# Causal attention over context and tokens, followed by an expert-routed feed-forward layer

A Trainium2 kernel in raw Bass, and a series of changes to it. Each change is traced through the code, then its result is given.

The `JOBS` list runs projections and transposes through eight PSUM banks: the tensor engine fills a bank and raises `proj_ready`, and the scalar engine copies it out. Each `q` or `k` result is cut into three bf16 parts in `piece` by the scalar, vector and GpSimd engines in turn, chained by `hi_done`, `lo_done`, `mid_done` and `low_done`, and the sync queue stores them to DRAM and stages them back as `q_st` and `k_st`. Eight head groups then go through six steps each: `scores` into one of three `st_ps` slots, exponentials into `pbuf`, masks on all steps but the first, and `values` into `o_ps`, with a row shift only when a computed bound exceeds a limit, by default derived from `SAFE`. After that the tokens are projected, routed to experts and sent through the feed-forward tiles. Each engine has its own instruction stream, and counted semaphores alone order one engine against another.

## The inputs

The reference program's inputs, by name, type and shape:

~~~text
x: float32 [2, 1024, 256]
ctx_1024: float32 [2, 154, 256]
L0_xattn_Wq: float32 [256, 256]
L0_xattn_Wkv: float32 [256, 512]
L0_xattn_Wout: float32 [256, 256]
L0_xattn_bout: float32 [256]
L0_ffn_Wg: float32 [256, 8]
L0_ffn_W1: float32 [8, 256, 512]
L0_ffn_W2: float32 [8, 512, 256]
~~~

## The kernel

This version passes the check below. Parts that the changes do not touch are left out, as marked.

~~~python
from contextlib import ExitStack
import concourse.bass as bass
from concourse import mybir
F32 = mybir.dt.float32
BF16 = mybir.dt.bfloat16
I32 = mybir.dt.int32
U32 = mybir.dt.uint32
U16 = mybir.dt.uint16
ALU = mybir.AluOpType
ACT = mybir.ActivationFunctionType
AX = mybir.AxisListType
P = 128
NB = 2
S = 1024
M = 154
D = 256
KT = D // P
H = 16
HD = D // H
NG = 4
GH = H // NG
J = M + S
JT = -(-J // P)
JP = JT * P
QT = S // P
T = NB * S
TT = T // P
E = 8
F = 512
FT = F // P
CAP = T // E
NS = (T + E * (P - 1)) // P + 1
SCALE = float(HD) ** -0.5
EPS = 1e-5
NPROD = 6
QPART = [0, 0, 1, 1, 0, 2]
KPART = [0, 1, 0, 1, 2, 0]
LAG = 7
NPIECES = 10
NREM = 3
XW = 2 * D
RING = 4
NST = 3
NS = -(-NS // RING) * RING
NS_MOST = (T // P + E // 2) // RING * RING
NOWHERE = 1 << 20
KROWS = NPROD * HD
SROWS = KROWS + 2
VC = 32
SAFE = 70.0
NEG = -1.0e30
def first_query(t):
    return max(0, t * P - M)
STEP_TILES = [[0], [5, 6], [4, 7], [3, 8, 9], [1], [2]]
assert sorted(sum(STEP_TILES, [])) == list(range(JT))
STEPS = []
for _tiles in STEP_TILES:
    _col = first_query(_tiles[0]) if len(_tiles) == 1 else 0
    STEPS.append([])
# ... lines 60 to 63 left out
NSTEP = len(STEPS)
assert NSTEP * GH % NST == 0
def max_pieces(qt):
    width, out = M + P * (qt + 1), []
    while width > 0:
        n = min(512, width)
        out.append((width - n, n))
        width -= n
    return out[::-1]
NPIECE = sum(len(max_pieces(qt)) for qt in range(QT))
def split_at_bank(c0, c1):
    out = []
    while c0 < c1:
        c = min(c1, (c0 // 512 + 1) * 512)
        out.append((c0, c))
        c0 = c
    return out
def halves(pieces):
    cut = min(range(1, len(pieces)), key=lambda i: abs(sum(p[2] - p[1] for p in pieces[:i]) - sum(p[2] - p[1] for p in pieces[i:])))
    return pieces[:cut], pieces[cut:]
VALUE_PIECES = [halves(sorted(((t, a, z, c0 - q0) for (t, q0, c0) in step for (a, z) in split_at_bank(q0, S)),
                              key=lambda p: -p[1])) for step in STEPS]
def xattn_ffn(nc, x, ctx, Wq, Wkv, Wout, bout, Wg, W1, W2, out, rows_d, qd, kd, force_shift=False):
    es = ExitStack()
    with es:
        def sb(name, shape, dt=F32):
            return es.enter_context(nc.sbuf_tensor(name, shape, dt))
        def sem(name):
            return es.enter_context(nc.semaphore(name))
# ... lines 93 to 96 left out
        VN = NB * JT * D
        v_all = wts[:, E * KT * F + E * FT * D - VN:].rearrange("p (b t n) -> p b t n", b=NB, t=JT)
        E_EARLY = (E * FT * D - VN) // (FT * D)
# ... lines 100 to 159 left out
        ps = es.enter_context(nc.psum_tensor("ps", [P, 4096], F32))
        def bank(i):
            return ps[:, 512 * i:512 * i + 512]
# ... lines 163 to 240 left out
        fx_ready = sem("fx_ready")
        fx_done = sem("fx_done")
        fh_ready = sem("fh_ready")
        fg_done = sem("fg_done")
        fw_done = sem("fw_done")
        fy_ready = sem("fy_ready")
        fy_done = sem("fy_done")
        def jobs_of(b):
            q = [[("q", b, m, n0, 512) for n0 in range(0, S, 512)] for m in range(KT)]
            k = [[("k", b, m, n0, min(512, J - n0)) for n0 in range(0, J, 512)] for m in range(KT)]
            v = [("v", b, t) for t in range(0, JT, 2)]
            flip = [[("t", b, q4, c) for c in range(KT)] for q4 in range(2)]
            jobs = [("c", b)] + flip[0] + [q[0][0], v[0], k[0][0], v[1]] + flip[1]
            if b == 0:
                return jobs + [q[0][1], k[0][1], k[0][2], q[1][0], v[2], q[1][1], v[3], k[1][0], v[4], k[1][1], k[1][2]]
            return (jobs + [("n", 0), q[0][1], k[0][1], k[0][2], q[1][0], v[2], q[1][1], k[1][0], k[1][1], k[1][2], v[3], v[4]]
                    + [("n", 1)])
        JOBS = jobs_of(0) + jobs_of(1)
        NBK = 8
        def job_bank(jn):
            return bank((jn - len(JOBS)) % NBK)
        def flipped(b, end):
            return b * (1 + 2 * KT) + 1 + (KT * (min(end - M - 1, S - 1) // 512 + 1) if end > M else 0)
        QK = [n for n, j in enumerate(JOBS) if j[0] in "qk"]
        TR = [n for n, j in enumerate(JOBS) if j[0] in "tc"]
        VJ = [n for n, j in enumerate(JOBS) if j[0] == "v"]
        PER_HALF = 5
        PER_B = PER_HALF * KT
        def n2_col(i):
            kind, b, m, n0, w = JOBS[QK[i]]
            return b * PER_B + m * PER_HALF + n0 // 512 + (0 if kind == "q" else S // 512)
        assert sorted(n2_col(i) for i in range(len(QK))) == list(range(len(QK)))
        def stores(slot, n):
            return len([i for i in range(n) if i % NPIECES == slot])
        work_at = [0]
        def work(n):
            a = mid[:, work_at[0]:work_at[0] + n]
            work_at[0] += n
            assert work_at[0] <= NB * NG * S
            return a
# ... lines 281 to 291 left out
        TE = TT * E
        route = [[v_st[i][:, :, :, :].rearrange("p t h c -> p (t h c)"), 0] for i in range(2)]
        def rwork(i, n):
            buf, at = route[i]
            route[i][1] += n
            assert route[i][1] <= JT * GH * VC
            return buf[:, at:at + n]
# ... lines 299 to 335 left out
        LOW = 14
        SHIFTS = [list(range(14, -1, -2)), list(range(LOW - 2, -1, -2))]
        ROUNDS = len(SHIFTS[0]) + len(SHIFTS[1])
# ... lines 339 to 349 left out
        def xt2_bank(t):
            return 0 if t + LAG >= TT + 2 and t % 2 else 6
        blk = es.enter_context(nc.Block())
        @blk.sync
        def _(sp):
            xr = x.rearrange("b (t p) d -> p (b t) d", p=P)
            n = TT // 4
            for i in range(4):
                sp.dma_start(xres[:, i * n:(i + 1) * n, :], xr[:, i * n:(i + 1) * n, :]).then_inc(x_in[i], 16)
                if i == 1:
                    sp.dma_start(wq_sb[:, :, :], Wq.rearrange("(k p) n -> p k n", p=P)).then_inc(w_in, 16)
                    sp.dma_start(wkv_sb[:, :, :], Wkv.rearrange("(k p) n -> p k n", p=P)).then_inc(w_in, 16)
            sp.dma_start(wout_sb[:, :, :], Wout.rearrange("(k p) n -> p k n", p=P)).then_inc(w2_small, 16)
            sp.dma_start(wg_sb[:, :, :], Wg.rearrange("(k p) n -> p k n", p=P)).then_inc(w2_small, 16)
            sp.dma_start(bias[:, :], bout.partition_broadcast(P)).then_inc(bias_in, 16)
            def store_pieces(i0, i1):
                for i in range(i0, i1):
                    kind, b, m, n0, w = JOBS[QK[i]]
                    sp.wait_ge(mid_done, i + 1)
                    sp.wait_ge(low_done, i + 1)
                    dst = (qd if kind == "q" else kd)[b, m, :, :, n0:n0 + w]
                    sp.dma_start(dst.rearrange("c p n -> p c n"), piece[:, i % NPIECES, :, 0:w]).then_inc(qk_out[i % NPIECES], 16)
            def stage(pa, b, m):
                for c in range(NPROD):
                    for st, src, part, w in ((q_st, qd, QPART, S), (k_st, kd, KPART, J)):
                        sp.dma_start(st[pa][c:KROWS:NPROD, :, 0:w],
                                     src[bass.ds(b, 1), bass.ds(m, 1), part[c], GH * HD * pa:GH * HD * (pa + 1), :]
                                     .rearrange("b m (r d) n -> d (b m r) n", d=HD)).then_inc(qk_in[pa], 16)
            def weights(es, which, dst, src, landed, k):
                for e in es:
                    sp.dma_start(dst[:, e * which:(e + 1) * which].rearrange("p (k n) -> p k n", k=k),
                                 src[e].rearrange("(k p) n -> p k n", p=P)).then_inc(landed, 16)
            def first_weights(es):
                weights(es, KT * F, w1_sb, W1, w1_in, KT)
            def second_weights(es):
                weights(es, FT * D, w2_sb, W2, w2_in, FT)
            store_pieces(0, PER_HALF)
            for i in range(NPIECES):
                sp.wait_ge(qk_out[i], 16 * stores(i, PER_HALF))
            stage(0, 0, 0)
            store_pieces(PER_HALF, PER_B)
            stage(1, 0, 0)
            store_pieces(PER_B, 2 * PER_B)
            for i in range(NPIECES):
                sp.wait_ge(qk_out[i], 16 * stores(i, 2 * PER_B))
            def shift_rows(pa, g0):
                sp.wait_ge(flag_done, g0 // (2 * KT) + 1)
                fl = sp.value_load(flag[0:1, bass.ds(g0 // (2 * KT), 1)], min_val=0, max_val=1)
                with sp.If(fl > 0):
                    sp.wait_ge(shT_ask[pa], g0 // 2 + 1)
                    for r in range(GH):
                        sp.dma_start(q_st[pa][KROWS:SROWS, r, :], shiftT[2 * r:2 * r + 2, :]).then_inc(sh_in[pa], 16)
            sp.wait_ge(lo_done, len(QK))
            shift_rows(0, 0)
            first_weights(range(0, 3))
            for it in range(NG - 1):
                shift_rows(1, it * 2 + 1)
                sp.wait_ge(pv_done, it * (2 * NSTEP) + NSTEP + 2)
                stage(0, (it + 1) // 2, (it + 1) % 2)
                if it < 2:
# ... lines 410 to 412 left out
                shift_rows(0, it * 2 + 2)
                sp.wait_ge(pv_done, it * (2 * NSTEP) + 2 * NSTEP + 2)
                stage(1, (it + 1) // 2, (it + 1) % 2)
            shift_rows(1, 2 * NG - 1)
            sp.wait_ge(v_in, 2 * NG)
            second_weights(range(E_EARLY, E))
            for c in range(TT // 4):
                sp.wait_ge(xn2_done, 4 * c + 4)
                sp.dma_start(rows_d.rearrange("(t p) n -> p t n", p=P)[:, 4 * c:4 * c + 4, :],
                             rows[:, 4 * c:4 * c + 4, :]).then_inc(rows_sent, 16)
            for u in range(RING):
                sp.wait_ge(sent[u], 16 * (NS_MOST // RING))
            sp.wait_ge(texp_done, 2)
            fl = sp.value_load(more[0:1, 0:1], min_val=0, max_val=1)
            with sp.If(fl > 0):
                for u in range(RING):
                    sp.wait_ge(sent[u], 16 * (NS // RING))
        @blk.gpsimd
        def _(pool):
            nc.gpsimd.memset(ones_b[:, :], 1.0).then_inc(ones_made, 1)
            nc.gpsimd.memset(zeros_b[:, :], 0.0).then_inc(ones_made, 1)
            nc.gpsimd.memset(ident[:, :], 0.0).then_inc(ident_made, 1)
            pool.wait_ge(ident_made, 1)
            nc.gpsimd.affine_select(out=ident[:, :], in_=ident[:, :], compare_op=ALU.not_equal, fill=1.0,
                                    base=0, pattern=[[-1, P]], channel_multiplier=1).then_inc(ident_made, 1)
            nc.gpsimd.iota(icol, pattern=[[1, P]], base=0, channel_multiplier=0).then_inc(iota_made, 1)
            nc.gpsimd.iota(irow[:, :], pattern=[[0, 1]], base=0, channel_multiplier=1).then_inc(iota_made, 1)
            nc.gpsimd.iota(jint[:, :], pattern=[[1, 4]], base=0, channel_multiplier=0).then_inc(iota_made, 1)
            nc.gpsimd.iota(tok[:, :], pattern=[[P, TT]], base=1, channel_multiplier=1).then_inc(iota_made, 1)
            nc.gpsimd.iota(slot_no[:, :], pattern=[[P, NS]], base=NOWHERE, channel_multiplier=1).then_inc(iota_made, 1)
            made = 0
            for i in range(2):
                nc.gpsimd.memset(v_st[i][:, :, :, :], 0.0).then_inc(st_made, 1)
                nc.gpsimd.memset(k_st[i][0:KROWS, :, J:JP].bitcast(F32), 0.0).then_inc(st_made, 1)
                made += 2
            pool.wait_ge(st_made, made)
            for i in range(2):
                nc.gpsimd.memset(v_st[i][:, 0:JT - 1, :, HD:HD + 1], 1.0).then_inc(st_made, 1)
                made += 1
            pool.wait_ge(st_made, made)
            for i in range(2):
                nc.gpsimd.memset(v_st[i][0:J - (JT - 1) * P, JT - 1, :, HD:HD + 1], 1.0).then_inc(st_made, 1)
                made += 1
            pool.wait_ge(st_made, made)
            nc.gpsimd.memset(tri[:, :], 0.0).then_inc(tri_made, 1)
            pool.wait_ge(tri_made, 1)
            nc.gpsimd.affine_select(out=tri[:, :], in_=tri[:, :], compare_op=ALU.is_ge, fill=NEG,
                                    base=0, pattern=[[-1, P]], channel_multiplier=1).then_inc(tri_made, 1)
            nc.gpsimd.memset(zero1[:, :], 0).then_inc(tri_made, 1)
            def load_v(pa, b, m):
                g = 2 * m + pa
                nc.gpsimd.tensor_copy(v_st[pa][:, :, :, 0:HD],
                                      v_all[:, bass.ds(b, 1), :, bass.ds(g * (GH * HD), GH * HD)]
                                      .rearrange("p b t (h c) -> p (b t) h c", h=GH)).then_inc(v_in, 1)
            for i in range(len(QK)):
                w = JOBS[QK[i]][4]
                if i == PER_B + 1:
                    pool.wait_ge(vcopy_done, len(VJ) // 2)
                    for pa in range(2):
                        load_v(pa, 0, 0)
                pool.wait_ge(mid_done, i + 1)
                nc.gpsimd.tensor_tensor(piece[:, i % NPIECES, 2, 0:w], rem[:, i % NREM, 0:w],
                                        piece[:, i % NPIECES, 1, 0:w], ALU.subtract).then_inc(low_done, 1)
            pool.wait_ge(bias_in, 16)
            pool.wait_ge(xn_done, TT)
            for t in range(TT):
                nc.gpsimd.tensor_tensor(xres[:, t, :], xres[:, t, :], bias, ALU.add).then_inc(biased, 1)
            pool.wait_ge(vcopy_done, len(VJ))
            with pool.Fori(0, NG - 1) as it:
                for pa in range(2):
                    pool.wait_ge(pv_done, it * (2 * NSTEP) + NSTEP * (pa + 1) + 2)
                    load_v(pa, (it + 1) // 2, (it + 1) % 2)
            pool.wait_ge(idx_done, 2)
            pool.wait_ge(rows_sent, 16 * (TT // 4))
            pool.wait_ge(ot_ready, TT)
            def take(u, k, at):
                nc.gpsimd.tensor_tensor(take_ix[u][:, :], slot_tok[:, bass.ds(k, 1)], zero1[:, :], ALU.add).then_inc(took, 1)
                pool.wait_ge(took, at)
                pool.sem_inc(index_there, 1)
                pool.indirect_dma_start(xs_sb[u], None, rows_d[:, :], bass.IndirectOffsetOnAxis(take_ix[u][:, :], 0),
                                        bounds_check=T - 1, oob_is_err=False).then_inc(xs_in[u], 16)
            out_rows = out.rearrange("b s d -> (b s) d")
            def give(u, k, at):
                pool.wait_ge(fy_done, k + 1 + 2)
                nc.gpsimd.tensor_tensor(give_ix[u][:, :], slot_tok[:, bass.ds(k, 1)], zero1[:, :], ALU.add).then_inc(took, 1)
                pool.wait_ge(took, at)
                pool.sem_inc(index_there, 1)
                pool.indirect_dma_start(out_rows, bass.IndirectOffsetOnAxis(give_ix[u][:, :], 0), y_sb[u], None,
                                        bounds_check=T - 1, oob_is_err=False).then_inc(sent[u], 16)
# ... lines 502 to 522 left out
                        take(u, it * RING + u, it * (2 * RING) + u + 1)
                    for u in range(RING):
                        pool.wait_ge(sent[u], it * 16)
                        give(u, it * RING + u, it * (2 * RING) + RING + u + 1)
        @blk.scalar
        def _(act):
            def root(c):
                act.wait_ge(ve_done, c + 1)
                nc.scalar.activation(rstd[:, 4 * c:4 * c + 4], ve[:, 4 * c:4 * c + 4], ACT.Sqrt).then_inc(sqrt_done, 1)
            act.dma_start(ctx_sb[:, :, 0, :], ctx[:, 0:P, :].rearrange("b p d -> p b d")).then_inc(ctx_in, 16)
            act.dma_start(ctx_sb[0:M - P, :, 1, :], ctx[:, P:M, :].rearrange("b p d -> p b d")).then_inc(ctx_in, 16)
            act.wait_ge(ones_made, 2)
            for i in range(2):
                act.dma_start(k_st[i][KROWS:SROWS, :, :].rearrange("p h n -> p (h n)").rearrange("p (a n) -> p a n", n=P),
                              ones_b[0:SROWS - KROWS, None, :].broadcast_to([SROWS - KROWS, GH * JP // P, P])).then_inc(ones_rows, 16)
                act.dma_start(q_st[i][KROWS:SROWS, :, :].rearrange("p h n -> p (h n)").rearrange("p (a n) -> p a n", n=P),
                              zeros_b[0:SROWS - KROWS, None, :].broadcast_to([SROWS - KROWS, GH * S // P, P])).then_inc(ones_rows, 16)
            root(0)
            nqk = nt = 0
            part_due = None
            def middle(i):
                w = JOBS[QK[i]][4]
                act.wait_ge(hi_done, i + 1)
                if i >= NREM:
                    act.wait_ge(norm_done, i - NREM + 1)
                nc.scalar.activation(sq[:, i % NREM, 0:w], piece[:, i % NPIECES, 0, 0:w], ACT.Square).then_inc(sq_done, 1)
                act.wait_ge(lo_done, i + 1)
                nc.scalar.copy(piece[:, i % NPIECES, 1, 0:w], rem[:, i % NREM, 0:w]).then_inc(mid_done, 1)
            for jn, job in enumerate(JOBS):
                if job[0] == "n":
                    continue
                act.wait_ge(proj_ready, jn + 1)
                bk, b = job_bank(jn), job[1]
                if job[0] == "t":
                    q4, k = job[2], job[3]
                    nc.scalar.copy(xcT[:, b, k, M + 512 * q4:M + 512 * q4 + 512], bk).then_inc(tr_done, 1)
                    nt += 1
                    if nt == KT:
                        root(1)
                elif job[0] == "c":
                    nc.scalar.copy(xcT[:, b, :, 0:M], bk[:, 0:KT * M].rearrange("p (k n) -> p k n", k=KT)).then_inc(tr_done, 1)
                elif job[0] == "v":
                    nc.scalar.copy(v_all[:, b, job[2]:job[2] + 2, :], bk.rearrange("p (t n) -> p t n", t=2)).then_inc(vcopy_done, 1)
                else:
                    w, sl = job[4], nqk % NPIECES
                    if nqk >= NPIECES:
                        act.wait_ge(qk_out[sl], 16 * (nqk // NPIECES))
                    nc.scalar.copy(piece[:, sl, 0, 0:w], bk[:, 0:w]).then_inc(hi_done, 1)
                if part_due is not None:
                    middle(part_due)
                    part_due = None
                if job[0] in "qk":
                    part_due = nqk
                    nqk += 1
                    if nqk == 3:
                        root(2)
                    if nqk == 6:
                        root(3)
                        nc.scalar.activation(warm[:, :], rstd[0:1, 0:1], ACT.Exp)
            assert part_due is None
            def exps(g0):
                for s in range(NSTEP):
                    c0 = STEPS[s][0][2]
                    c1 = STEPS[s][-1][2] + S - STEPS[s][-1][1]
                    for r in range(GH):
                        act.wait_ge(st_ready, (g0 * NSTEP + s) * GH + r + 1)
                        if r == 0:
                            act.wait_ge(pv_done, g0 * NSTEP + s + 1)
                        nc.scalar.activation(pbuf[:, s % 2, r, c0:c1], st_ps[(s * GH + r) % NST][:, c0:c1], ACT.Exp,
                                             scale=SCALE).then_inc(exp_done, 1)
            with act.Fori(0, NG) as it:
                for pa in range(2):
                    exps(it * 2 + pa)
            for t in range(TT + LAG + 1):
                if t >= 1 and t <= TT:
                    act.wait_ge(ont_ready, t)
                    if t >= 3:
                        act.wait_ge(wo_ready, t - 2)
                    nc.scalar.copy(onT_sb[:, (t - 1) % 2, :], bank(2 + (t - 1) % 2)[:, 0:D]).then_inc(ont_done, 1)
                if t >= 2 and (t - 2) % 4 == 3 and t - 2 < TT:
                    c = (t - 2) // 4
                    act.wait_ge(ve2_done, c + 1)
                    nc.scalar.activation(rstd[:, 4 * c:4 * c + 4], ve[:, 4 * c:4 * c + 4], ACT.Sqrt).then_inc(sqrt2_done, 1)
                u = t - LAG
                if 0 <= u < TT:
# ... lines 608 to 618 left out
            def ffn_w(pa, k):
                e = act.value_load(r_texp[0:1, bass.ds(k, 1)], min_val=0, max_val=E - 1)
                act.wait_ge(fh_ready, k + 1)
                nc.scalar.copy(w1c_sb[pa], w1_sb[:, bass.ds(e * (KT * F), KT * F)]).then_inc(fw_done, 1)
            def ffn_x(pa, k):
                act.wait_ge(fx_ready, k + 1)
                act.wait_ge(fh_ready, k + 1)
                nc.scalar.copy(xT_sb[pa], bank(pa)[:, 0:D]).then_inc(fx_done, 1)
            def ffn_h(pa, k):
                act.wait_ge(fh_ready, k + 1 + 2)
                act.wait_ge(fy_ready, k + 1)
                nc.scalar.activation(hT_sb[pa], bank(2 + pa), ACT.Gelu).then_inc(fg_done, 1)
            def tiles(k, last):
                for u in range(RING):
                    nxt = u < RING - 1 or not last
                    if nxt:
                        ffn_w((u + 1) % 2, k + u + 1)
                    ffn_h(u % 2, k + u)
                    if nxt:
                        ffn_x((u + 1) % 2, k + u + 1)
# ... lines 639 to 650 left out
        def _(pe):
            pe.sem_inc(exp_done, NST)
            pe.sem_inc(pv_done, 2)
            pe.sem_inc(fh_ready, 2)
            pe.sem_inc(fy_ready, 2)
            def free_bank(jn):
                if jn in VJ:
                    pe.wait_ge(vcopy_done, VJ.index(jn) + 1)
                elif jn in TR:
                    pe.wait_ge(tr_done, TR.index(jn) + 1)
                elif jn in QK:
                    pe.wait_ge(lo_done, QK.index(jn) + 1)
                else:
                    pe.wait_ge(flag_done, JOBS[jn][1] + 1)
            for jn, job in enumerate(JOBS):
                b, bk = job[1], job_bank(jn)
                if jn >= NBK:
                    free_bank(jn - NBK)
                if job[0] == "t":
                    q4, k = job[2], job[3]
                    for i in range(4):
                        pe.wait_ge(xn_done, b * QT + 4 * q4 + i + 1)
                        last = nc.tensor.transpose(bk[:, i * P:(i + 1) * P],
                                                   xn[:, b * QT + 4 * q4 + i, k * P:(k + 1) * P], ident[:, :])
                elif job[0] == "c":
                    pe.wait_ge(ident_made, 2)
# ... lines 677 to 706 left out
                last.then_inc(proj_ready, 1)
            for jn in range(len(JOBS) - NBK, len(JOBS) - 2):
                free_bank(jn)
            pe.wait_ge(low_done, len(QK))
            pe.wait_ge(ones_rows, 16 * 4)
            def scores(pa, s, r, g0):
                pe.wait_ge(exp_done, (g0 * NSTEP + s) * GH + r + 1)
                for (t, q0, c0) in STEPS[s]:
                    for (a, z) in split_at_bank(c0, c0 + S - q0):
                        last = nc.tensor.matmul(st_ps[(s * GH + r) % NST][:, a:z], k_st[pa][:, r, t * P:(t + 1) * P],
                                                q_st[pa][:, r, q0 + a - c0:q0 + z - c0], start=True, stop=True)
                last.then_inc(st_ready, 1)
            def values(pa, s, g0, half):
                pieces = VALUE_PIECES[s][half]
                if s == 0:
                    for jn in range(len(JOBS) - 2, len(JOBS)):
                        free_bank(jn)
                    pe.wait_ge(o_free, g0 + 1)
                    pe.wait_ge(v_in, g0 + 1)
                    pe.wait_ge(exp_done, (g0 * NSTEP + s) * GH + GH + NST)
                else:
                    pe.wait_ge(mask_done, g0 * ((NSTEP - 1) * GH) + s * GH)
                for (t, a, z, dc) in pieces:
                    for r in range(GH):
                        last = nc.tensor.matmul(o_ps[32 * r:32 * r + 32, a:z], v_st[pa][:, t, r, :],
                                                pbuf[:, s % 2, r, a + dc:z + dc],
                                                start=(t == 0), stop=(t == STEP_TILES[-1][-1]), skip_group_check=True)
                if half == 1:
                    last.then_inc(pv_done, 1)
            def maxima(pa, g0):
                pe.wait_ge(exp_done, g0 * (NSTEP * GH) + NST)
                i = 0
                for r in range(GH):
# ... lines 740 to 756 left out
                pe.wait_ge(sh_in[pa], g0 // 2 * (16 * GH) + 16 * GH)
            def values_before(half, pa, s, g0, before_g):
                if s > 0:
                    values(pa, s - 1, g0, half)
                elif before_g is not None:
                    values(1 - pa, NSTEP - 1, before_g, half)
            def group(pa, g0, before_g=None):
                pe.wait_ge(qk_in[pa], g0 // 2 * (16 * 2 * NPROD) + 16 * 2 * NPROD)
                pe.wait_ge(flag_done, g0 // (2 * KT) + 1)
                fl = pe.value_load(flag[0:1, bass.ds(g0 // (2 * KT), 1)], min_val=0, max_val=1)
                with pe.If(fl > 0):
                    maxima(pa, g0)
                for s in range(NSTEP):
                    for r in range(NST):
                        scores(pa, s, r, g0)
                    for half in range(2):
                        values_before(half, pa, s, g0, before_g)
                    for r in range(NST, GH):
                        scores(pa, s, r, g0)
# ... lines 776 to 780 left out
            for half in range(2):
                values(1, NSTEP - 1, 2 * NG - 1, half)
            pe.wait_ge(o_free, 2 * NG + 1)
            pe.wait_ge(w2_small, 32)
            def rows_out(t):
                if t >= 2:
                    pe.wait_ge(on_done, t - 1)
                for g in range(NG):
                    last = nc.tensor.transpose(bank(t % 2)[:, g * P:(g + 1) * P],
                                               oT[:, t // QT, g, (t % QT) * P:(t % QT + 1) * P], ident[:, :])
                last.then_inc(ot_ready, 1)
            def back(t):
                pe.wait_ge(on_done, t + 1)
                if t >= 2:
                    pe.wait_ge(ont_done, t - 1)
                for k in range(KT):
                    last = nc.tensor.transpose(bank(2 + t % 2)[:, k * P:(k + 1) * P], on_sb[:, t % 2, k * P:(k + 1) * P], ident[:, :])
                last.then_inc(ont_ready, 1)
            def wout(t):
                pe.wait_ge(ont_done, t + 1)
                if t >= 2:
                    pe.wait_ge(x1_done, t - 1)
                for k in range(KT):
                    last = nc.tensor.matmul(bank(4 + t % 2)[:, 0:D], onT_sb[:, t % 2, k * P:(k + 1) * P], wout_sb[:, k, :],
                                            start=(k == 0), stop=(k == KT - 1))
                last.then_inc(wo_ready, 1)
# ... lines 807 to 814 left out
            def logits(t):
                pe.wait_ge(xt2_done, t + 1)
                for k in range(KT):
                    last = nc.tensor.matmul(bank(7)[:, t * E:(t + 1) * E], xt2_sb[:, t % 2, k * P:(k + 1) * P], wg_sb[:, k, :],
                                            start=(k == 0), stop=(k == KT - 1))
                last.then_inc(lg_ready, 1)
# ... lines 821 to 831 left out
            def keep_running(n):
                for _ in range(n):
                    nc.tensor.matmul(bank(4)[:, 0:P], ones_b[:, :], same_e[:, :], start=True, stop=True)
            pe.wait_ge(probs_done, 1)
            nc.tensor.transpose(bank(0)[:, 0:P], r_probs, ident[:, :]).then_inc(pt_ready, 1)
            for i in range(ROUNDS):
                pe.wait_ge(cnt_done, i + 1)
                nc.tensor.matmul(bank(1)[:, 0:3], same_e[:, :], cnt_b[:, 0:3], start=True, stop=True).then_inc(tot_ready, 1)
            pe.wait_ge(cnt_done, ROUNDS + 1)
            nc.tensor.matmul(bank(1)[:, 0:1], same_e[:, :], cnt_b[:, 0:1], start=True, stop=True)
            nc.tensor.matmul(bank(2)[:, 0:1], prev_e[:, :], cnt_b[:, 1:2], start=True, stop=True).then_inc(tot_ready, 1)
            pe.wait_ge(sel_done, 1)
            nc.tensor.transpose(bank(0)[:, 0:P], r_sel, ident[:, :]).then_inc(selT_ready, 1)
# ... lines 845 to 852 left out
            def ffn_xt(u, k, nth):
                pa = u % 2
                pe.wait_ge(xs_in[u], nth)
                pe.wait_ge(fx_done, k + 1)
                for kk in range(KT):
                    last = nc.tensor.transpose(bank(pa)[:, kk * P:(kk + 1) * P], xs_sb[u][:, kk * P:(kk + 1) * P], ident[:, :])
                last.then_inc(fx_ready, 1)
# ... lines 860 to 880 left out
            def first(k, nth):
                ffn_xt(0, k, nth)
                ffn_w1(0, k)
                ffn_xt(1, k + 1, nth)
            def tiles(k, nth, last):
                for u in range(RING):
                    if u + 1 < RING or not last:
                        ffn_w1((u + 1) % 2, k + u + 1)
                    if u + 2 < RING or not last:
                        ffn_xt((u + 2) % RING, k + u + 2, nth if u + 2 < RING else nth + 16)
                    ffn_w2(u % 2, k + u)
# ... lines 892 to 901 left out
        def _(v):
            steps = [0]
            def seq(ins):
                steps[0] += 1
                ins.then_inc(dve_step, 1)
                v.wait_ge(dve_step, steps[0])
            v.sem_inc(o_free, 1)
            v.sem_inc(fy_done, 2)
            for pa in range(2):
                v.sem_inc(mx_done[pa], 2)
            nc.vector.memset(xcT[:, :, :, J:JP], 0.0).then_inc(pad_done, 1)
            def statistics(t, src):
                seq(nc.vector.bn_stats(stats[:, t, :], src))
                nc.vector.bn_aggr(mv[:, t, :], stats[:, t, :]).then_inc(dve_step, 1)
                steps[0] += 1
            def variances(c, done):
                v.wait_ge(dve_step, steps[0])
                nc.vector.tensor_scalar_add(ve[:, 4 * c:4 * c + 4], mv[:, 4 * c:4 * c + 4, 1], EPS).then_inc(done, 1)
# ... lines 920 to 940 left out
            def rows_in(c):
                normalise(c, sqrt_done, lambda t: xres[:, t, :], lambda t: xn[:, t, :], xn_done)
# ... lines 943 to 955 left out
            def head_constants():
                v.wait_ge(iota_made, 5)
                v.wait_ge(ident_made, 2)
                nc.vector.tensor_copy(ident_b[:, :], ident[:, :]).then_inc(pad_done, 1)
                indices(ALU.logical_shift_right, 4)
                nc.vector.tensor_scalar(heads[:, :], fcol[:, :], frow[:, 0:1], None, ALU.is_equal).then_inc(heads_made, 1)
                v.wait_ge(heads_made, 1)
            def expert_constants():
                indices(ALU.bitwise_and, E - 1)
                seq(nc.vector.tensor_scalar(same_e[:, :], fcol[:, :], frow[:, 0:1], None, ALU.is_equal))
                indices(ALU.logical_shift_right, 3)
                seq(nc.vector.tensor_scalar(prev_e[:, :], fcol[:, :], frow[:, 0:1], None, ALU.is_gt))
                seq(nc.vector.tensor_tensor(prev_e[:, :], prev_e[:, :], same_e[:, :], ALU.mult))
            def order_constants():
                indices(None, 0)
                seq(nc.vector.tensor_scalar(before[:, :], fcol[:, :], frow[:, 0:1], None, ALU.is_gt))
                seq(nc.vector.tensor_scalar(seen[:, :], fcol[:, :], frow[:, 0:1], None, ALU.is_ge))
            def digit_constants():
                for i, sh in enumerate(SHIFTS[0] + SHIFTS[1]):
                    nc.vector.tensor_scalar(digit[:, i, :], jint[:, :], float(1 << sh), None, ALU.mult).then_inc(dve_step, 1)
                    steps[0] += 1
                v.wait_ge(dve_step, steps[0])
            def bound(b):
                v.wait_ge(norm_done, PER_B * (b + 1))
                for m in range(KT):
                    o = b * PER_B + m * PER_HALF
                    for c, (a, z) in enumerate([(o, o + 2), (o + 2, o + PER_HALF)]):
                        nc.vector.reduce_max(bpeak[:, b, m, c:c + 1], n2[:, a:z], AX.X).then_inc(bound_done, 1)
            def set_flag(b):
                jn = JOBS.index(("n", b))
                v.wait_ge(proj_ready, jn + 1)
                limit = (SAFE / SCALE) ** 2 if not force_shift else -1.0
                seq(nc.vector.tensor_copy(bsum, job_bank(jn)[0:1, 0:KT * P]))
                seq(nc.vector.tensor_tensor(bsum, bsum, job_bank(jn)[0:1, KT * P:2 * KT * P], ALU.mult))
                seq(nc.vector.reduce_max(bnd[0:1, 0:1], bsum, AX.X))
                nc.vector.tensor_scalar(flag[0:1, b:b + 1], bnd[0:1, 0:1], limit, None, ALU.is_gt).then_inc(flag_done, 1)
            DURING = {1: [lambda: stats_in(2)], 2: [lambda: rows_in(2)], 4: [lambda: stats_in(3)], 5: [lambda: rows_in(3)],
                      7: [head_constants], PER_B - 1: [lambda: bound(0)], PER_B + 2: [lambda: set_flag(0)],
                      PER_B + 3: [expert_constants], PER_B + 5: [order_constants], PER_B + 6: [digit_constants]}
            for i in range(len(QK)):
                kind, b, m, n0, w = JOBS[QK[i]]
                v.wait_ge(hi_done, i + 1)
                if i >= NREM:
                    v.wait_ge(low_done, i - NREM + 1)
                nc.vector.tensor_tensor(rem[:, i % NREM, 0:w], job_bank(QK[i])[:, 0:w],
                                        piece[:, i % NPIECES, 0, 0:w], ALU.subtract).then_inc(lo_done, 1)
                v.wait_ge(sq_done, i + 1)
                nc.vector.reduce_max(n2[:, n2_col(i):n2_col(i) + 1], sq[:, i % NREM, 0:w], AX.X).then_inc(norm_done, 1)
                for extra in DURING.get(i, []):
                    extra()
            bound(1)
            set_flag(1)
            def take_maxima(pa, g0):
                i = 0
                for r in range(GH):
                    for qt in range(QT):
                        for j, (c0, w) in enumerate(max_pieces(qt)):
                            v.wait_ge(mx_ready[pa], (g0 // 2) * (GH * NPIECE) + i + 1)
                            nc.vector.reduce_max(mx[:, r, qt, j:j + 1], st_ps[0][:, 512 * (i % 2):512 * (i % 2) + w],
                                                 AX.X).then_inc(mx_done[pa], 1)
                            i += 1
                v.wait_ge(mx_done[pa], (g0 // 2) * (GH * NPIECE) + GH * NPIECE + 2)
                hi = shift[:, :, :, 0].rearrange("p q h -> p h q")
                nc.vector.tensor_reduce(mrow, mx, AX.X, ALU.max, negate=True).then_inc(sh_done[pa], 1)
                v.wait_ge(sh_done[pa], g0 // 2 * 3 + 1)
                nc.vector.tensor_copy(hi, mrow[:, :, :]).then_inc(sh_done[pa], 1)
                v.wait_ge(sh_done[pa], g0 // 2 * 3 + 2)
                nc.vector.tensor_tensor(shift[:, :, :, 1].rearrange("p q h -> p h q"), mrow[:, :, :], hi,
                                        ALU.subtract).then_inc(sh_done[pa], 1)
                v.wait_ge(shT_ready[pa], g0 // 2 + 1)
                nc.vector.tensor_copy(shiftT[:, :], st_ps[0][0:2 * GH, 0:512].bitcast(BF16)).then_inc(shT_ask[pa], 1)
            def masks(g0):
                for s in range(1, NSTEP):
                    for r in range(GH):
                        v.wait_ge(exp_done, (g0 * NSTEP + s) * GH + r + 1 + NST)
                        for (t, q0, c0) in STEPS[s]:
                            w = min(P, S - q0)
                            off = 0
                            if t == 1:
                                w, off = 2 * P - M, M - P
                            a = pbuf[:, s % 2, r, c0:c0 + w]
                            last = nc.vector.scalar_tensor_tensor(a, a, 3.0e38, seen[:, off:off + w], ALU.min, ALU.mult)
                        last.then_inc(mask_done, 1)
            def take_outputs(pa, g0):
                v.wait_ge(biased, TT)
                v.wait_ge(pv_done, g0 * NSTEP + NSTEP + 2)
                nc.vector.tensor_copy(
                    oT[:, bass.ds(g0 // (2 * KT), 1), bass.ds(g0 % (2 * KT), 1), :].rearrange("p b g n -> p (b g n)"),
                    o_ps).then_inc(o_free, 1)
            def group(pa, g0, before_g=None):
                fl = v.value_load(flag[0:1, bass.ds(g0 // (2 * KT), 1)], min_val=0, max_val=1)
                with v.If(fl > 0):
                    take_maxima(pa, g0)
                if before_g is not None:
                    take_outputs(1 - pa, before_g)
                masks(g0)
            seq(nc.vector.memset(mx, -3.0e38))
            v.wait_ge(flag_done, 2)
            group(0, 0)
            with v.Fori(0, NG - 1) as it:
                group(1, it * 2 + 1, it * 2)
                group(0, it * 2 + 2, it * 2 + 1)
            group(1, 2 * NG - 1, 2 * NG - 2)
            take_outputs(1, 2 * NG - 1)
            def normalise_heads(t):
                v.wait_ge(ot_ready, t + 1)
                src = bank(t % 2).rearrange("p (g c) -> p g c", c=32)
                if t >= 2:
                    v.wait_ge(ont_ready, t - 1)
                seq(nc.vector.reciprocal(rec[:, t % 2, :], src[:, :, HD]))
                nc.vector.tensor_tensor(on_sb[:, t % 2, :].rearrange("p (h c) -> p h c", c=HD), src[:, :, 0:HD],
                                        rec[:, t % 2, :, None].broadcast_to([P, H, HD]), ALU.mult).then_inc(on_done, 1)
            for t in range(TT + 2):
                if t < TT:
# ... lines 1070 to 1093 left out
            seq(nc.vector.reduce_max(r_max, lg, AX.X))
            nc.vector.tensor_tensor(pr, lg, r_max[:, :, None].broadcast_to([P, TT, E]), ALU.subtract).then_inc(lsub_done, 1)
            v.wait_ge(lexp_done, 1)
            seq(nc.vector.reduce_sum(r_max, pr, AX.X))
            seq(nc.vector.reciprocal(r_max, r_max))
            nc.vector.tensor_tensor(pr, pr, r_max[:, :, None].broadcast_to([P, TT, E]), ALU.mult).then_inc(probs_done, 1)
            v.wait_ge(pt_ready, 1)
            seq(nc.vector.tensor_copy(r_PT, bank(0)[:, 0:P]))
# ... lines 1102 to 1197 left out
            def ffn_y(u, k, nth, left):
                v.wait_ge(fy_ready, k + 1 + 2)
                v.wait_ge(xs_in[u], nth)
                if left is not None:
                    v.wait_ge(sent[u], left)
                nc.vector.scalar_tensor_tensor(y_sb[u], bank(6 + u % 2)[:, 0:D], slot_gate[:, bass.ds(k, 1)], xs_sb[u][:, D:XW],
                                               ALU.mult, ALU.add).then_inc(fy_done, 1)
# ... lines 1205 to 1215 left out
_INS = ["x", "ctx_1024", "L0_xattn_Wq", "L0_xattn_Wkv", "L0_xattn_Wout", "L0_xattn_bout",
        "L0_ffn_Wg", "L0_ffn_W1", "L0_ffn_W2"]
_OUTS = [((NB, S, D), "float32")]
_SCRATCH = [("token_rows", (T, XW), F32),
            ("q_cut", (NB, KT, 3, P, S), BF16),
            ("k_cut", (NB, KT, 3, P, J), BF16)]
def kernel(**inputs):
# ... lines 1223 to 1227 left out
    for name in _INS:
        a = _np.ascontiguousarray(inputs[name])
        arrays[f"in_{name}"] = a
        args.append(nc.dram_tensor(f"in_{name}", a.shape, mybir.dt.from_np(a.dtype), kind="ExternalInput").ap())
    for i, (shape, dtype) in enumerate(_OUTS):
        args.append(nc.dram_tensor(f"out_{i}", shape, mybir.dt.from_np(_np.dtype(dtype)), kind="ExternalOutput").ap())
    for name, shape, dtype in _SCRATCH:
        args.append(nc.dram_tensor(name, shape, dtype, kind="Internal").ap())
# ... lines 1236 to 1239 left out
~~~

## The check

Each version is built for the chip and then run in the instruction-level simulator with its race detector on. The run must end, and the outputs must be finite and agree with the reference within bounds. A version can fail by a data race (a PSUM bank conflict among them), a semaphore race, a deadlock, NaN or inf, wrong values, a read of memory that it has not written, or a refusal by the build. The simulator fills memory that was never written with NaN and refuses most reads of bytes that still belong to an earlier tile.

## Change 1, to the kernel above

~~~diff
--- before.py
+++ after.py
@@ -47,7 +47,7 @@
 KROWS = NPROD * HD
 SROWS = KROWS + 2
 VC = 32
-SAFE = 70.0
+SAFE = 60.0
 NEG = -1.0e30
 def first_query(t):
     return max(0, t * P - M)
@@ -542,10 +542,6 @@
             part_due = None
             def middle(i):
                 w = JOBS[QK[i]][4]
-                act.wait_ge(hi_done, i + 1)
-                if i >= NREM:
-                    act.wait_ge(norm_done, i - NREM + 1)
-                nc.scalar.activation(sq[:, i % NREM, 0:w], piece[:, i % NPIECES, 0, 0:w], ACT.Square).then_inc(sq_done, 1)
                 act.wait_ge(lo_done, i + 1)
                 nc.scalar.copy(piece[:, i % NPIECES, 1, 0:w], rem[:, i % NREM, 0:w]).then_inc(mid_done, 1)
             for jn, job in enumerate(JOBS):
@@ -568,6 +564,9 @@
                     if nqk >= NPIECES:
                         act.wait_ge(qk_out[sl], 16 * (nqk // NPIECES))
                     nc.scalar.copy(piece[:, sl, 0, 0:w], bk[:, 0:w]).then_inc(hi_done, 1)
+                    if nqk >= NREM:
+                        act.wait_ge(norm_done, nqk - NREM + 1)
+                    nc.scalar.activation(sq[:, nqk % NREM, 0:w], bk[:, 0:w], ACT.Square).then_inc(sq_done, 1)
                 if part_due is not None:
                     middle(part_due)
                     part_due = None
@@ -660,6 +659,7 @@
                     pe.wait_ge(tr_done, TR.index(jn) + 1)
                 elif jn in QK:
                     pe.wait_ge(lo_done, QK.index(jn) + 1)
+                    pe.wait_ge(sq_done, QK.index(jn) + 1)
                 else:
                     pe.wait_ge(flag_done, JOBS[jn][1] + 1)
             for jn, job in enumerate(JOBS):
~~~

The change lowers `SAFE` to 60, moves the `Square` out of `middle` so that it reads the projection bank right after the `hi_done` copy, and makes the tensor engine wait on `sq_done` in `free_bank`. Two things are to be checked: whether every read of a bank is properly ordered against its other accesses, and whether the earlier `norm_done` wait can always be met.

Job 3 is the first `q` projection, and `job_bank(3)` is `bank((3 - 42) % 8)`, bank 1. The scalar engine copies it into `piece`, raising `hi_done` to 1, and the new `Square` then reads the same `bk[:, 0:w]`. The vector engine passes `v.wait_ge(hi_done, i + 1)` on the copy's count and reads `job_bank(QK[i])[:, 0:w]` in its subtraction. Its `sq_done` wait stands after that subtraction, and the new line in `free_bank` holds only the tensor engine.

So nothing orders the `Square` against the subtraction. The Trainium skill's page on PSUM states that two engines on one bank and quadrant at the same time collide, reads against reads included, and that colliding reads mostly get wrong data.

The moved `norm_done` wait asks for vector iteration `nqk - 3`. That needs `hi_done` and `sq_done` up to `nqk - 2`, raised by scalar instructions already issued, and `low_done` up to `nqk - 5`, whose `middle` calls also stand earlier. That wait can be met; the first projection's two reads of bank 1 are the race.

Verdict: it fails with a data race.

Result: the version failed with a data race.

~~~text
PsumBankConflict: PSUM bank conflict (core 0): DVE READ(ps) and the earlier Activation READ(ps) both use PSUM bank 1, partitions 0-31, and nothing orders them: the earlier instruction is Activation instruction #13 and engine DVE is only synchronized with Activation instructions through #12. Two engines may not access one 2048-byte PSUM bank within the same 32-partition quadrant at the same time, reads included and whether or not their bytes overlap (here partitions 0-127 on Activation and 0-127 on DVE): the bank is one single-ported RAM per partition and the hardware does not arbitrate. On trn2 the NEFF runs to completion and NRT reports TRAINIUM_NC_ERROR_TYPE_PSUM_COLLISION (NRT_EXEC_COMPLETED_WITH_ERR, code 1004), a colliding read can return corrupted data and a colliding Activation or DVE write is mostly dropped; measured for every pairing of a PE write, an Activation read or write and a DVE read or write in one block, clean across quadrants and across banks. Order the two with a semaphore wait, or put them on different banks. (neuron-cc's scheduler fences such pairs, in a pass concourse does not run; Tile serializes the accesses to each PSUM bank.)
[cut]
~~~

## Change 2, to the kernel above

~~~diff
--- before.py
+++ after.py
@@ -47,7 +47,7 @@
 KROWS = NPROD * HD
 SROWS = KROWS + 2
 VC = 32
-SAFE = 70.0
+SAFE = 60.0
 NEG = -1.0e30
 def first_query(t):
     return max(0, t * P - M)
@@ -574,9 +574,9 @@
                 if job[0] in "qk":
                     part_due = nqk
                     nqk += 1
-                    if nqk == 3:
+                    if nqk == 4:
                         root(2)
-                    if nqk == 6:
+                    if nqk == 5:
                         root(3)
                         nc.scalar.activation(warm[:, :], rstd[0:1, 0:1], ACT.Exp)
             assert part_due is None
@@ -590,9 +590,8 @@
                             act.wait_ge(pv_done, g0 * NSTEP + s + 1)
                         nc.scalar.activation(pbuf[:, s % 2, r, c0:c1], st_ps[(s * GH + r) % NST][:, c0:c1], ACT.Exp,
                                              scale=SCALE).then_inc(exp_done, 1)
-            with act.Fori(0, NG) as it:
-                for pa in range(2):
-                    exps(it * 2 + pa)
+            for g in range(2 * NG):
+                exps(g)
             for t in range(TT + LAG + 1):
                 if t >= 1 and t <= TT:
                     act.wait_ge(ont_ready, t)
@@ -662,8 +661,13 @@
                     pe.wait_ge(lo_done, QK.index(jn) + 1)
                 else:
                     pe.wait_ge(flag_done, JOBS[jn][1] + 1)
+            def shifted(b):
+                pe.wait_ge(flag_done, b + 1)
+                return pe.value_load(flag[0:1, b:b + 1], min_val=0, max_val=1)
             for jn, job in enumerate(JOBS):
                 b, bk = job[1], job_bank(jn)
+                if jn == len(JOBS) - 1:
+                    fl = shifted(0)
                 if jn >= NBK:
                     free_bank(jn - NBK)
                 if job[0] == "t":
~~~

The change lowers `SAFE`, moves `root(2)` to `nqk == 4` and `root(3)` to `nqk == 5`, unrolls the `exps` loop, and loads a flag through `shifted(0)` before the last job. Two things are to be checked: whether the `flag_done` wait in `shifted(0)` can be met at that point, and whether each `root` call's `ve_done` wait can be met at its new place.

`shifted(0)` runs at `jn` 41 and waits for `flag_done` 1. Job 29 is `("n", 0)`, so at `jn` 37 the call `free_bank(29)` has already waited for `flag_done` 1. The new wait adds no condition, and the unrolled `exps(g)` covers the same groups 0 to 7.

`root(2)` now follows job 10 and needs three `ve_done` counts. `stats_in(2)` runs after vector iteration 1, which needs `sq_done` 2 from `middle(1)`, executed in job 6. That one is met.

`root(3)` now follows job 11, which holds `q`/`k` piece 4 and leaves `part_due = 4`; `middle(4)` will run only in job 12. `root(3)` waits for `ve_done` 4. The entry `4: [lambda: stats_in(3)]` runs at the end of vector iteration 4, behind `v.wait_ge(sq_done, i + 1)`, that is `sq_done` 5. The fifth count belongs to the `Square` of `middle(4)`, behind `root(3)` on the scalar engine. The circle is closed: `lo_done` stays at 5, GpSimd waits for `mid_done` 5, and the tensor engine stops at job 20 for `lo_done` 6.

Verdict: it deadlocks.

Result: the version deadlocked.

~~~text
DeadlockException: Deadlock detected!
simulate(): machine quiescent with 31 timeline(s) still parked — deadlock:
  core 0 I-2117: parked on SemWait { wait: SyncWait { sync_type: semaphore, id: 153, ant_name: Some("lo_done"), wait_mode: sem_ge_imm, wait_value: Some(6), wait_reg: None }, receive_overhead_ns: 12 }
  core 0 I-482: parked on SemWait { wait: SyncWait { sync_type: semaphore, id: 154, ant_name: Some("mid_done"), wait_mode: sem_ge_imm, wait_value: Some(5), wait_reg: None }, receive_overhead_ns: 35 }
  core 0 I-484: parked on DeviceAcquire { device: Engine { engine: Pool, component: WAIT_STAGE }, role: OTHER, parts: DeviceParts { mask: 65535, mode: 0 } }
  core 0 I-486: parked on DeviceAcquire { device: Engine { engine: Pool, component: WAIT_STAGE }, role: OTHER, parts: DeviceParts { mask: 65535, mode: 0 } }
[cut]
~~~

## Change 3, to the kernel above

~~~diff
--- before.py
+++ after.py
@@ -590,9 +590,8 @@
                             act.wait_ge(pv_done, g0 * NSTEP + s + 1)
                         nc.scalar.activation(pbuf[:, s % 2, r, c0:c1], st_ps[(s * GH + r) % NST][:, c0:c1], ACT.Exp,
                                              scale=SCALE).then_inc(exp_done, 1)
-            with act.Fori(0, NG) as it:
-                for pa in range(2):
-                    exps(it * 2 + pa)
+            for g in range(2 * NG):
+                exps(g)
             for t in range(TT + LAG + 1):
                 if t >= 1 and t <= TT:
                     act.wait_ge(ont_ready, t)
@@ -662,8 +661,13 @@
                     pe.wait_ge(lo_done, QK.index(jn) + 1)
                 else:
                     pe.wait_ge(flag_done, JOBS[jn][1] + 1)
+            def shifted(b):
+                pe.wait_ge(flag_done, b + 1)
+                return pe.value_load(flag[0:1, b:b + 1], min_val=0, max_val=1)
             for jn, job in enumerate(JOBS):
                 b, bk = job[1], job_bank(jn)
+                if jn == len(JOBS) - 1:
+                    fl = shifted(0)
                 if jn >= NBK:
                     free_bank(jn - NBK)
                 if job[0] == "t":
@@ -713,8 +717,11 @@
                 pe.wait_ge(exp_done, (g0 * NSTEP + s) * GH + r + 1)
                 for (t, q0, c0) in STEPS[s]:
                     for (a, z) in split_at_bank(c0, c0 + S - q0):
-                        last = nc.tensor.matmul(st_ps[(s * GH + r) % NST][:, a:z], k_st[pa][:, r, t * P:(t + 1) * P],
-                                                q_st[pa][:, r, q0 + a - c0:q0 + z - c0], start=True, stop=True)
+                        for c in range(0, P, 32):
+                            last = nc.tensor.matmul(st_ps[(s * GH + r) % NST][c:c + 32, a:z],
+                                                    k_st[pa][:, r, t * P + c:t * P + c + 32],
+                                                    q_st[pa][:, r, q0 + a - c0:q0 + z - c0], start=True, stop=True,
+                                                    skip_group_check=True)
                 last.then_inc(st_ready, 1)
             def values(pa, s, g0, half):
                 pieces = VALUE_PIECES[s][half]
~~~

The change unrolls the `exps` loop, adds a flag load through `shifted(0)` before the last job, and splits each matmul in `scores` into four of 32 output partitions. Two things are to be checked: whether all four parts of `st_ps` hold the right scores when `st_ready` rises, and whether the `flag_done` wait in `shifted(0)` can be met there.

The loop takes `c` = 0, 32, 64 and 96. Key columns `t * P + c` to `t * P + c + 31` of `k_st` go to output partitions `c` to `c + 31`, so partition p still holds key `t * P + p`, over the same rows and the same `q_st` columns. Each part is a complete product, and its `start=True` clears written-bits only in its own quadrant of the bank, without touching data, so no part spoils another.

`last` is the `c = 96` part of the final piece. The Trainium skill's page on TensorE states that matmuls complete in program order, so one `st_ready` count per call covers all parts, and the scalar engine's target `(g0 * NSTEP + s) * GH + r + 1` still fits. The `exp_done` wait stands ahead of all four parts, so slot reuse stays guarded.

`shifted(0)` waits for `flag_done` 1 at `jn` 41. Job 29 is `("n", 0)`, and at `jn` 37 `free_bank(29)` has already waited for that count. The unrolled `exps(g)` visits groups 0 to 7, the values of `it * 2 + pa`. Every wait is met and every score is in place.

Verdict: it passes the check.

Result: the version passed the check.

## Change 4, to the kernel above

~~~diff
--- before.py
+++ after.py
@@ -470,6 +470,8 @@
                     pool.wait_ge(vcopy_done, len(VJ) // 2)
                     for pa in range(2):
                         load_v(pa, 0, 0)
+                pool.wait_ge(lo_done, i + 1)
+                nc.gpsimd.tensor_copy(piece[:, i % NPIECES, 1, 0:w], rem[:, i % NREM, 0:w]).then_inc(mid_done, 1)
                 pool.wait_ge(mid_done, i + 1)
                 nc.gpsimd.tensor_tensor(piece[:, i % NPIECES, 2, 0:w], rem[:, i % NREM, 0:w],
                                         piece[:, i % NPIECES, 1, 0:w], ALU.subtract).then_inc(low_done, 1)
@@ -478,7 +480,7 @@
             for t in range(TT):
                 nc.gpsimd.tensor_tensor(xres[:, t, :], xres[:, t, :], bias, ALU.add).then_inc(biased, 1)
             pool.wait_ge(vcopy_done, len(VJ))
-            with pool.Fori(0, NG - 1) as it:
+            for it in range(NG - 1):
                 for pa in range(2):
                     pool.wait_ge(pv_done, it * (2 * NSTEP) + NSTEP * (pa + 1) + 2)
                     load_v(pa, (it + 1) // 2, (it + 1) % 2)
@@ -529,14 +531,10 @@
             def root(c):
                 act.wait_ge(ve_done, c + 1)
                 nc.scalar.activation(rstd[:, 4 * c:4 * c + 4], ve[:, 4 * c:4 * c + 4], ACT.Sqrt).then_inc(sqrt_done, 1)
+            act.wait_ge(ones_made, 1)
+            nc.scalar.activation(warm[:, :], ones_b[0:1, 0:1], ACT.Sqrt)
             act.dma_start(ctx_sb[:, :, 0, :], ctx[:, 0:P, :].rearrange("b p d -> p b d")).then_inc(ctx_in, 16)
             act.dma_start(ctx_sb[0:M - P, :, 1, :], ctx[:, P:M, :].rearrange("b p d -> p b d")).then_inc(ctx_in, 16)
-            act.wait_ge(ones_made, 2)
-            for i in range(2):
-                act.dma_start(k_st[i][KROWS:SROWS, :, :].rearrange("p h n -> p (h n)").rearrange("p (a n) -> p a n", n=P),
-                              ones_b[0:SROWS - KROWS, None, :].broadcast_to([SROWS - KROWS, GH * JP // P, P])).then_inc(ones_rows, 16)
-                act.dma_start(q_st[i][KROWS:SROWS, :, :].rearrange("p h n -> p (h n)").rearrange("p (a n) -> p a n", n=P),
-                              zeros_b[0:SROWS - KROWS, None, :].broadcast_to([SROWS - KROWS, GH * S // P, P])).then_inc(ones_rows, 16)
             root(0)
             nqk = nt = 0
             part_due = None
~~~

The change adds a GpSimd copy of `rem` into `piece` that increments `mid_done`, unrolls the GpSimd `load_v` loop, adds a warm-up `Sqrt`, and deletes the scalar queue's four constant-row DMAs. Two things are to be checked: whether `mid_done` counts each finished middle piece exactly once, and whether `ones_rows` reaches `16 * 4` with rows `KROWS:SROWS` written.

For `i` = 0 the new GpSimd line waits for `lo_done` 1 and copies `rem[:, 0, 0:512]` into `piece[:, 0, 1, 0:512]`, raising `mid_done`. `middle(0)` is untouched: the scalar engine also waits for `lo_done` 1, copies the same slice into the same bytes of `piece`, and raises `mid_done`. One count from the vector engine releases both writers, and neither waits for the other.

`mid_done` therefore rises twice per piece, 40 times for 20 pieces. Its first count can come from either copy, so `pool.wait_ge(mid_done, i + 1)` can pass while the other copy is still writing the slot. The two writes of `piece` at the first projection are a data race.

The tensor engine waits for `ones_rows` 64, which was sized for exactly the four deleted DMAs at 16 each, and the diff adds no increment in their place. This is a second fault: the wait cannot be met and rows 96 and 97 lose their constants. It stands behind the whole `JOBS` loop and the wait for `low_done` 20, so the double write at piece 0 is met first.

Verdict: it fails with a data race.

Result: the version failed with a data race.

~~~text
RaceCondition: Single-core race (core 0)
WRITE(wts) without proper synchronization with prior op WRITE(wts) which is Pool instruction #26, but this WRITE is only synchronized with Pool instructions through #9.
Prior Instruction I-474 :  PL TensorCopy wait:S[lo_done]>=1 out=[dt.bfloat16@wts_set+512:[[32768, 128], [1, 512]]] in=[dt.float32@pbuf_set+6656:[[8192, 128], [1, 512]]]  update:S[mid_done]++1
Current Instruction I-936 : ACT TensorCopy wait:S[lo_done]>=1 out=[dt.bfloat16@wts_set+512:[[32768, 128], [1, 512]]] in=[dt.float32@pbuf_set+6656:[[8192, 128], [1, 512]]]  update:S[mid_done]++1
~~~

## Change 5, to the kernel above

~~~diff
--- before.py
+++ after.py
@@ -247,14 +247,15 @@
         fy_done = sem("fy_done")
         def jobs_of(b):
             q = [[("q", b, m, n0, 512) for n0 in range(0, S, 512)] for m in range(KT)]
-            k = [[("k", b, m, n0, min(512, J - n0)) for n0 in range(0, J, 512)] for m in range(KT)]
+            k = [[("k", b, m, a, z - a) for (a, z) in ((0, M), (M, M + 512), (M + 512, J))] for m in range(KT)]
             v = [("v", b, t) for t in range(0, JT, 2)]
             flip = [[("t", b, q4, c) for c in range(KT)] for q4 in range(2)]
-            jobs = [("c", b)] + flip[0] + [q[0][0], v[0], k[0][0], v[1]] + flip[1]
             if b == 0:
-                return jobs + [q[0][1], k[0][1], k[0][2], q[1][0], v[2], q[1][1], v[3], k[1][0], v[4], k[1][1], k[1][2]]
-            return (jobs + [("n", 0), q[0][1], k[0][1], k[0][2], q[1][0], v[2], q[1][1], k[1][0], k[1][1], k[1][2], v[3], v[4]]
-                    + [("n", 1)])
+                return ([("c", b), k[0][0]] + flip[0] + [q[0][0], v[0], k[0][1], v[1]] + flip[1]
+                        + [q[0][1], k[0][2], q[1][0], k[1][0], v[2], k[1][1], v[3], q[1][1], v[4], k[1][2]])
+            return ([("c", b), k[0][0], k[1][0]] + flip[0] + [q[0][0], k[0][1]] + flip[1]
+                    + [("n", 0), q[0][1], v[0], k[0][2], q[1][0], q[1][1], k[1][1], k[1][2], v[1], v[2], v[3], v[4],
+                       ("n", 1)])
         JOBS = jobs_of(0) + jobs_of(1)
         NBK = 8
         def job_bank(jn):
@@ -268,7 +269,7 @@
         PER_B = PER_HALF * KT
         def n2_col(i):
             kind, b, m, n0, w = JOBS[QK[i]]
-            return b * PER_B + m * PER_HALF + n0 // 512 + (0 if kind == "q" else S // 512)
+            return b * PER_B + m * PER_HALF + (n0 // 512 if kind == "q" else S // 512 + (n0 + 512 - M) // 512)
         assert sorted(n2_col(i) for i in range(len(QK))) == list(range(len(QK)))
         def stores(slot, n):
             return len([i for i in range(n) if i % NPIECES == slot])
@@ -362,6 +363,12 @@
             sp.dma_start(wout_sb[:, :, :], Wout.rearrange("(k p) n -> p k n", p=P)).then_inc(w2_small, 16)
             sp.dma_start(wg_sb[:, :, :], Wg.rearrange("(k p) n -> p k n", p=P)).then_inc(w2_small, 16)
             sp.dma_start(bias[:, :], bout.partition_broadcast(P)).then_inc(bias_in, 16)
+            sp.wait_ge(ones_made, 2)
+            for i in range(2):
+                sp.dma_start(k_st[i][KROWS:SROWS, :, :].rearrange("p h n -> p (h n)").rearrange("p (a n) -> p a n", n=P),
+                             ones_b[0:SROWS - KROWS, None, :].broadcast_to([SROWS - KROWS, GH * JP // P, P])).then_inc(ones_rows, 16)
+                sp.dma_start(q_st[i][KROWS:SROWS, :, :].rearrange("p h n -> p (h n)").rearrange("p (a n) -> p a n", n=P),
+                             zeros_b[0:SROWS - KROWS, None, :].broadcast_to([SROWS - KROWS, GH * S // P, P])).then_inc(ones_rows, 16)
             def store_pieces(i0, i1):
                 for i in range(i0, i1):
                     kind, b, m, n0, w = JOBS[QK[i]]
~~~

The change cuts the `k` jobs at `M` and `M + 512`, reorders both batches' jobs, adapts `n2_col`, and adds constant-row DMAs to the sync queue. Two things are to be checked: whether rows `KROWS:SROWS` of `k_st` and `q_st` have ordered writes fully covered by the `ones_rows` wait, and whether `middle(0)`'s `lo_done` wait can be met at its place relative to `root(1)`.

The scalar queue still issues its four constant-row DMAs after `act.wait_ge(ones_made, 2)`. The new sync lines issue the same four after `sp.wait_ge(ones_made, 2)`. Both queues write `k_st[0][KROWS:SROWS, :, :]`, rows 96 and 97, and no semaphore wait stands between the two writes.

The count breaks too: eight DMAs give `ones_rows` 128, while the tensor engine waits for 64. The Trainium skill's page on DMA states that a transfer whose slowest dimension is 2 uses two engines and that the sequencer posts the other 14 counts immediately. Eight times 14 is 112, so the wait could pass before any row has landed. The double write of `k_st[0]` is the data race.

`middle(0)` now runs in job 2, ahead of `root(1)` in job 3. `DURING` holds only blocks 2 and 3 of `rows_in`, and jobs 8 and 9 need block 1, so `rows_in(1)` precedes the vector loop and depends on `root(1)`. `middle(0)` waits for `lo_done` 1 from that loop: a second fault, a deadlock. The DMAs depend on no job, so the race is met first.

Verdict: it fails with a data race.

Result: the version failed with a data race.

~~~text
RaceCondition: Single-core race (core 0)
WRITE(k_st0) without proper synchronization with prior op WRITE(k_st0) that updates ones_rows to 16, but this WRITE only waited on ones_rows >= 0. Both are SDMA packets (numbered per (queue, engine) ring, over the whole run, in the order their producers registered them): prior is packets on HWDGE queue of Activation (qActDynamicHW) engines 0,1 (#2 on engine 0); current is packets on HWDGE queue of SP (qSPDynamicHW) engines 0,1 (#9 on engine 0): different DMA queues, and nothing but a waited semaphore orders packets across queues. Remedy: wait the earlier DMA's semaphore before issuing the late [cut]
[cut]
~~~

## Change 6, to the kernel above

~~~diff
--- before.py
+++ after.py
@@ -1026,6 +1026,8 @@
                 nc.vector.tensor_copy(shiftT[:, :], st_ps[0][0:2 * GH, 0:512].bitcast(BF16)).then_inc(shT_ask[pa], 1)
             def masks(g0):
                 for s in range(1, NSTEP):
+                    if g0 == 0 and s == NSTEP - 2:
+                        digit_constants()
                     for r in range(GH):
                         v.wait_ge(exp_done, (g0 * NSTEP + s) * GH + r + 1 + NST)
                         for (t, q0, c0) in STEPS[s]:
@@ -1042,8 +1044,7 @@
                 nc.vector.tensor_copy(
                     oT[:, bass.ds(g0 // (2 * KT), 1), bass.ds(g0 % (2 * KT), 1), :].rearrange("p b g n -> p (b g n)"),
                     o_ps).then_inc(o_free, 1)
-            def group(pa, g0, before_g=None):
-                fl = v.value_load(flag[0:1, bass.ds(g0 // (2 * KT), 1)], min_val=0, max_val=1)
+            def group(pa, g0, fl, before_g=None):
                 with v.If(fl > 0):
                     take_maxima(pa, g0)
                 if before_g is not None:
@@ -1051,11 +1052,10 @@
                 masks(g0)
             seq(nc.vector.memset(mx, -3.0e38))
             v.wait_ge(flag_done, 2)
-            group(0, 0)
-            with v.Fori(0, NG - 1) as it:
-                group(1, it * 2 + 1, it * 2)
-                group(0, it * 2 + 2, it * 2 + 1)
-            group(1, 2 * NG - 1, 2 * NG - 2)
+            for g in range(2 * NG):
+                if g % (2 * KT) == 0:
+                    fl = v.value_load(flag[0:1, g // (2 * KT):g // (2 * KT) + 1], min_val=0, max_val=1)
+                group(g % 2, g, fl, g - 1 if g else None)
             take_outputs(1, 2 * NG - 1)
             def normalise_heads(t):
                 v.wait_ge(ot_ready, t + 1)
~~~

The change unrolls the vector engine's group loop, loads `fl` once per batch instead of once per group, and calls `digit_constants` inside `masks` for the first group. Two things are to be checked: whether the `fl` given to each `group` is its batch's flag, and whether `digit` may be written at that point with the `dve_step` counts still matching.

`2 * KT` is 4, so `fl` is loaded at `g` = 0 from `flag[0:1, 0:1]` and at `g` = 4 from `flag[0:1, 1:2]`. Groups 0 to 3 belong to batch 0 and groups 4 to 7 to batch 1, which is the index `g0 // (2 * KT)` that each group used. Both loads stand behind `v.wait_ge(flag_done, 2)`, so both flags are written. The unrolled calls keep parity `g % 2` and predecessor `g - 1`, and group 0 gets `None`.

`masks` calls `digit_constants` only for `g0` = 0 and `s` = 4, outside `v.If`, so its code is emitted once and executed once. `SHIFTS` holds 8 and 7 entries: 15 instructions raise `dve_step` by 15, `steps[0]` grows by 15, and the closing wait matches.

The call at `PER_B + 6` remains, and it ended with its own `dve_step` wait, so the same engine overwrites finished values with the same `jint` products. No printed line reads `digit` before the routing rounds, and the passing kernel has to keep the values of that earlier call until then, so the bytes of `digit` are already reserved through all the groups. `jint` was awaited through `iota_made` in `head_constants`. The call waits only on its own counts, so it delays the masks but blocks nobody.

Verdict: it passes the check.

Result: the version passed the check.
